# A change to a kernel

A Trainium2 kernel in raw Bass for eight cores. Each change is traced through the code before it is run; then its result is given, and at the end why.

## The inputs

The reference program's inputs, by name, type and shape, before any split over the cores:

~~~text
L0_attn_a_x: float32 [16, 1024, 256]
L0_attn_a_Wq: float32 [256, 128]
L0_attn_a_bq: float32 [128]
L0_attn_a_Wk: float32 [256, 128]
L0_attn_a_bk: float32 [128]
L0_attn_a_Wv: float32 [256, 128]
L0_attn_a_bv: float32 [128]
L0_attn_a_Wg: float32 [256, 128]
L0_attn_a_bg: float32 [128]
L0_attn_a_Wo: float32 [128, 256]
L0_attn_a_bo: float32 [256]
L0_attn_a_gamma: float32 [256]
L0_attn_a_beta: float32 [256]
L0_attn_b_conv_w: float32 [256, 1, 4]
L0_attn_b_conv_b: float32 [256]
L0_attn_b_Win: float32 [256, 80]
L0_attn_b_b_in: float32 [80]
L0_attn_b_Wout: float32 [16, 256]
L0_attn_b_b_out: float32 [256]
L0_attn_b_A_log: float32 [16]
L0_ffn_w_gate: float32 [704, 256]
L0_ffn_w_up: float32 [704, 256]
L0_ffn_w_down: float32 [256, 704]
~~~

## The kernel

This version passes the check below. Parts that the changes do not touch are left out, as marked.

~~~python
from contextlib import ExitStack
import concourse.bass as bass
from concourse import mybir
F32 = mybir.dt.float32
F16 = mybir.dt.float16
BF16 = mybir.dt.bfloat16
I32 = mybir.dt.int32
ALU = mybir.AluOpType
ACT = mybir.ActivationFunctionType
AX_X = mybir.AxisListType.X
P = 128
CORES = 8
QUADRANT = 32
LN_EPS = 1e-5
QBLOCK = 16
SCALE_FLOOR = 1e-12
MAGIC = 1.125 * 2.0 ** 22
NUDGE = 2.0 ** -22
X_LIFT, W_LIFT, H_LIFT = 2.0 ** 10, 2.0 ** 7, 2.0 ** -9
def chunks_of(count, size):
    return [(i, min(size, count - i)) for i in range(0, count, size)]
def live(n, count):
    return 0 <= n < count
class Programs:
    def __init__(self, span, sync, gpsimd, tensor, scalar, vector):
        self.span = span
        self.sync, self.gpsimd, self.tensor, self.scalar, self.vector = sync, gpsimd, tensor, scalar, vector
def broadcast(ap, shape):
    return ap.to_broadcast(list(shape))
class WeightQuantizer:
    GATE, UP, DOWN = range(3)
    def __init__(self, nc, ctx, ident, ident16, w_gate, w_up, w_down, gateT, upT, downT, downT_low, units, floors,
                 peak_bank, turn_banks):
        def sb(name, shape, dtype=F32):
            return ctx.enter_context(nc.sbuf_tensor(f"w_{name}", shape, dtype))
        def sem(name):
            return ctx.enter_context(nc.semaphore(f"w_{name}"))
# ... lines 38 to 66 left out
    def rows(self, j):
        t, k = self.jobs[j]
        return self.w[:, self.starts[j]:self.starts[j] + t * k]
    def blocks(self, tensor, j):
        t, k = self.jobs[j]
        start = self.starts[j] // QBLOCK
        return tensor[:, start:start + t * k // QBLOCK]
    def load_gate(self, sp):
        half, full = P // 2, self.full
        gate = self.rows(0).rearrange("p (m k) -> p m k", k=self.hidden)
        body = full * P
        sp.dma_start(gate[:, 0:full], self.w_gate[0:body].rearrange("(m p) k -> p m k", p=P)).then_inc(self.loaded[0], 16)
        sp.dma_start(gate[0:half, full], self.w_gate[body:self.inter]).then_inc(self.loaded[0], 16)
        sp.dma_start(gate[half:P, full], self.w_up[0:half]).then_inc(self.loaded[0], 16)
    def load_others(self, sp):
        sp.dma_start(self.rows(1).rearrange("p (m k) -> p m k", k=self.hidden),
                     self.w_up[P // 2:self.inter].rearrange("(m p) k -> p m k", p=P)).then_inc(self.loaded[1], 16)
        sp.dma_start(self.rows(2).rearrange("p (m k) -> p m k", k=self.inter),
                     self.w_down.rearrange("(m p) k -> p m k", p=P)).then_inc(self.loaded[2], 16)
    SCALE_STEPS = 3
# ... lines 87 to 100 left out
    def peaks_on_vector(self, dve):
        nc, half = self.nc, P // 2
        dve.wait_ge(self.scaled, self.SCALE_STEPS * 3)
        per_tile = self.hidden // QBLOCK
        middle = self.full * per_tile
        up_end = middle + (self.full + 1) * per_tile
        for column, part, first, end in ((self.GATE, slice(0, half), 0, middle + per_tile), (self.GATE, slice(half, P), 0, middle),
                                         (self.UP, slice(0, half), middle + per_tile, up_end), (self.UP, slice(half, P), middle, up_end),
                                         (self.DOWN, slice(0, P), up_end, self.scale.shape[1])):
            nc.vector.tensor_reduce(self.peaks[part, column:column + 1], self.scale[part, first:end], AX_X,
                                    ALU.max).then_inc(self.peaked, 1)
    PEAKED = 6
    def peaks_on_tensor(self, pe):
        pe.wait_ge(self.peaked, self.PEAKED)
        self.nc.tensor.transpose(self.peaks_ps, self.peaks[:], self.ident[:]).then_inc(self.peaks_turned, 1)
    def powers_on_vector(self, dve):
        nc = self.nc
        dve.wait_ge(self.peaks_turned, 1)
        nc.vector.tensor_reduce(self.peak[:], self.peaks_ps, AX_X, ALU.max).then_inc(self.peak_ready, 1)
        dve.wait_ge(self.peak_ready, 1)
        nc.vector.tensor_scalar(self.peak_bits[:], self.peak[:].bitcast(I32), 0x7F800000, None,
                                ALU.bitwise_and).then_inc(self.peak_ready, 1)
    def powers_on_tensor(self, pe):
        pe.wait_ge(self.peak_ready, 2)
        self.nc.tensor.matmul(self.unit_ps, broadcast(self.peak_bits[:].bitcast(F32), [3, P]), self.ident[0:3, 0:3],
                              start=True, stop=True).then_inc(self.unit_spread, 1)
    LIFTED = 12
    def lifts_on_vector(self, dve):
        nc, unit, inv_unit, units, products, ready = self.nc, self.unit, self.inv_unit, self.units, self.products, self.lift_ready
        IB, XB = self.inter // QBLOCK, self.hidden // QBLOCK
# ... lines 131 to 148 left out
    def multiply_on_pool(self, pool, j):
        t, k = self.jobs[j]
        blocks = t * k // QBLOCK
        pool.wait_ge(self.inverse_ready, j + 1)
        if j >= 2:
            pool.wait_ge(self.quantized, j - 1)
        self.nc.gpsimd.tensor_tensor(self.t[:, j % 2, 0:t * k].rearrange("p (b e) -> p b e", e=QBLOCK),
                                     self.rows(j).rearrange("p (b e) -> p b e", e=QBLOCK),
                                     broadcast(self.blocks(self.inverse, j).unsqueeze(2), [P, blocks, QBLOCK]),
                                     ALU.mult).then_inc(self.t_ready, 1)
    def magnitude_on_scalar(self, act, j):
        t, k = self.jobs[j]
        act.wait_ge(self.t_ready, j + 1)
        if j >= 1:
            act.wait_ge(self.quantized, j)
        self.nc.scalar.activation(self.magic[:, 0:t * k], self.t[:, j % 2, 0:t * k], ACT.Abs, scale=MAGIC).then_inc(self.magic_ready, 1)
# ... lines 165 to 190 left out
    def turn_rounds(self):
        rounds = []
        row_tiles = [(0, m) for m in range(self.full + 1)] + [(1, m) for m in range(self.full)]
        edge = self.inter
        for first, count in chunks_of(len(row_tiles), 4):
            for c in range(self.hidden // P):
                turns = [(self.rows(j)[:, m * self.hidden + c * P:m * self.hidden + (c + 1) * P], slice(i * P, (i + 1) * P))
                         for i, (j, m) in enumerate(row_tiles[first:first + count])]
                leaves = []
                for weight, dest, lo, hi in ((self.GATE, self.gateT, 0, edge), (self.UP, self.upT, edge, 2 * edge)):
                    begin, end = max(lo, first * P), min(hi, (first + count) * P)
                    if begin < end:
                        parts = [dest[:, o, c, begin - lo:end - lo] for o in range(2)]
                        leaves.append((weight, slice(begin - first * P, end - first * P), *parts))
                rounds.append((turns, max(j for j, _ in row_tiles[first:first + count]) + 1, leaves))
        D = self.hidden
        for first, count in chunks_of(self.downT.shape[1], 2):
            turns = []
            for c in range(first, first + count):
                at = (c - first) * D
                for i in range(D // P):
                    cols = slice(at + i * P, at + (i + 1) * P)
                    turns.append((self.down[:, i, c * P:(c + 1) * P], cols))
            rounds.append((turns, 3, [(self.DOWN, slice(0, count * D), self.downT[:, first:first + count],
                                       self.downT_low[:, first:first + count])]))
        return rounds
    def highs_through(self, r):
        return sum(len(leaves) for _, _, leaves in self.rounds[:r + 1])
    def lows_through(self, r):
        return self.highs_through(r)
    def bank(self, r):
        return self.turn_banks[:, r % self.turn_banks.shape[1]]
    def shaped(self, ap, like):
        return ap if len(like.shape) == 2 else ap.rearrange("p (a b) -> p a b", b=like.shape[2])
    def turn_on_tensor(self, pe, r):
        turns, jobs, _ = self.rounds[r]
        pe.wait_ge(self.quantized, jobs)
        before = r - self.turn_banks.shape[1]
        if before >= 0:
            pe.wait_ge(self.high_ready, self.highs_through(before))
            pe.wait_ge(self.low_ready, self.lows_through(before))
        for source, cols in turns:
            last = self.nc.tensor.transpose(self.bank(r)[:, cols], source, self.ident[:])
        last.then_inc(self.turned, 1)
    def high_on_scalar(self, act, r):
        act.wait_ge(self.turned, r + 1)
        act.wait_ge(self.lift_ready, self.LIFTED)
        for weight, cols, high, _ in self.rounds[r][2]:
            self.nc.scalar.activation(high, self.shaped(self.bank(r)[:, cols], high), ACT.Identity,
                                      scale=self.lift[:, weight:weight + 1]).then_inc(self.high_ready, 1)
    def low_on_vector(self, dve, r):
        leaves = self.rounds[r][2]
        dve.wait_ge(self.high_ready, self.highs_through(r))
        for weight, cols, high, low in leaves:
            self.nc.vector.scalar_tensor_tensor(low, self.shaped(self.bank(r)[:, cols], high), self.lift[:, weight:weight + 1], high,
                                                ALU.mult, ALU.subtract).then_inc(self.low_ready, 1)
def idle_products(nc, zeros, out, count):
    for _ in range(count):
        nc.tensor.matmul(out, zeros[:, 0:out.shape[0]], zeros[:], start=True, stop=True)
def gated_attention(nc, ctx, banks, zeros, ident, level_masks, load_ident, load_masks, load_state_space, later_loads, quantizer_of, x_in, x_res, Wq, bq, Wk, bk, Wv, bv, Wg, bg, Wo, bo, gamma, beta):
    batches, seq, D = x_in.shape
    S = Wq.shape[1]
    T = 4
    G = T * P
    groups = batches * seq // G
    per_batch = seq // G
    DC = D // P
    BASE = 32
    SMALL = 6
    HALVES = 2
    LEVELS = 8 * HALVES
    STEPS = 8 * HALVES
    assert S == P and per_batch == 2
    def sb(name, shape):
        return ctx.enter_context(nc.sbuf_tensor(name, shape, F32))
    def sem(name):
        return ctx.enter_context(nc.semaphore(name))
    w_qkg = sb("w_qkg", [P, 3, DC, S])
    w_v = sb("w_v", [P, DC, S])
    w_o = sb("w_o", [P, D])
    b_qkg = sb("b_qkg", [P, 3])
    bv_all = sb("bv_all", [P, S])
    bo_all = sb("bo_all", [P, D])
    gamma_all = sb("gamma_all", [P, D])
    beta_all = sb("beta_all", [P, D])
    minus_half, eps = sb("minus_half", [P, T]), sb("eps", [P, T])
    bn, ybn = sb("bn", [P, T, 6]), sb("ybn", [P, T, 6])
    x_mv = sb("x_mv", [P, 2, T, 2])
    x_rstd = sb("x_rstd", [P, 2, T])
    x_shift = sb("x_shift", [P, 2, T])
    minus_one = sb("minus_one", [P, T])
    y_mv = sb("y_mv", [P, T, 2])
    y_rstd, y_shift = sb("y_rstd", [P, T]), sb("y_shift", [P, T])
    norm = sb("norm", [P, T, D])
    residual = sb("residual", [P, 2, T, D])
    normT = sb("normT", [P, DC, G])
    qk = sb("qk", [P, 2, 2, G])
    g = sb("g", [P, 2, G])
    total = sb("total", [P, G])
    v = sb("v", [P, 2, T, S])
    masked = sb("masked", [P, SMALL, T, BASE])
    diagonal = sb("diagonal", [P, T, BASE])
    scoresT = sb("scoresT", [P, T, P])
    keys = sb("keys", [P, T, S])
    state = sb("state", [P, 2 * T, S])
    outT = keys[:].rearrange("p t s -> p (t s)")
    y = sb("y", [P, T, D])
    small_ps = banks[:, 0:2].rearrange("p b c -> p (b c)")
    off_ps = banks[:, 2].rearrange("p (t c) -> p t c", t=T)
    y_ps, proj_ps = banks[:, 3:5], banks[:, 5:8]
    keys_ps = out_ps = y_ps[:, 0, :]
    update_ps = y_ps[:, 1, :]
    idle_keys_ps, idle_update_ps = keys_ps[:, 0:2 * P], update_ps[:, 0:2 * P]
    zeros_ready = sem("zeros_ready")
    ident_in, masks_in, weights_in, biases_in, bo_in, beta_in, output_in, later_in = (
        sem("ident_in"), sem("masks_in"), sem("a_weights_in"), sem("a_biases_in"), sem("bo_in"), sem("beta_in"),
        sem("a_output_in"), sem("later_in"))
    x_loaded = [sem(f"x_loaded{i}") for i in range(2)]
    constants = sem("a_constants")
    bn_ready, x_stats, x_rstd_ready, norm_ready = sem("bn_ready"), sem("x_stats"), sem("x_rstd_ready"), sem("norm_ready")
    x_eps_ready, y_eps_ready = sem("x_eps_ready"), sem("y_eps_ready")
    x_shift_ready = sem("x_shift_ready")
    normT_done, normT_ready = sem("normT_done"), sem("normT_ready")
    q_done, k_done, g_done, v_done = sem("q_done"), sem("k_done"), sem("g_done"), sem("v_done")
    q_ready, k_ready, g_ready, v_ready = sem("q_ready"), sem("k_ready"), sem("g_ready"), sem("v_ready")
    level_done, decay_ready = sem("level_done"), sem("decay_ready")
    masked_ready, diagonal_ready = sem("masked_ready"), sem("diagonal_ready")
    off_ready, scores_ready = sem("off_ready"), sem("scores_ready")
    keys_done, keys_ready, update_done, state_ready = sem("keys_done"), sem("keys_ready"), sem("update_done"), sem("state_ready")
    out_done, outT_ready, y_done, y_ready = sem("out_done"), sem("outT_ready"), sem("y_done"), sem("y_ready")
    ybn_ready, y_stats, y_rstd_ready, z_ready = sem("ybn_ready"), sem("y_stats"), sem("y_rstd_ready"), sem("z_ready")
    y_shift_ready, scaled_ready = sem("y_shift_ready"), sem("scaled_ready")
    beta_ready, bo_ready, x1_ready = sem("beta_ready"), sem("bo_ready"), sem("x1_ready")
    x_view = x_in.rearrange("b (h t p) d -> (b h) p t d", t=T, p=P)
    tot = [g]
    at = 0
    for i in range(1, 8):
        n = G >> i
        tot.append(total[:, at:at + n])
        at += n
    quantizer = quantizer_of(ctx, update_ps, proj_ps)
    PLACES = 4
    ALL = (0, 1, 2)
    turn_places = [(groups, place) for place in range(PLACES)]
    rounds = len(quantizer.rounds)
    MULTIPLY_STEP, MAGNITUDE_STEP, ROUND_STEP = [0, 1, 3], [1, 2, 3], [1, 2, 3]
    BETA_STEP = [1, 2, 4, 4]
    MIDDLE = 4
    def rounds_at(k, place):
        if (k, place) not in turn_places:
            return ()
        i = turn_places.index((k, place))
        return range(i * rounds // len(turn_places), (i + 1) * rounds // len(turn_places))
    START_IDLE = 56
    LEVEL_IDLE = {(0, 1, 0): 16, (0, 5, 0): 20, (0, 7, 1): 4, (1, 7, 1): 4, (2, 7, 1): 4,
                  (3, 5, 0): 10, (3, 6, 1): 10, (3, 7, 1): 6}
    KEYS_IDLE, TURNED_IDLE, SCORES_IDLE, OUT_IDLE = [3, 3, 3, 12], 4, [4, 4, 4, 1], [0, 0, 0, 14]
    span = (-1, groups + 2)
    WEIGHTS, BIASES, OUTPUT = 16 * 4, 16 * 4, 16 * 2
    def tile(n, t):
        return x_res[:, bass.ds(n * T + t, 1), :].rearrange("p o d -> p (o d)")
    def sync(sp):
        def load(n, i):
            sp.dma_start(x_res[:, bass.ds(n * T, T), :], x_view[bass.ds(n, 1)].rearrange("o p t d -> p (o t) d")
                         ).then_inc(x_loaded[i], 16)
        load(0, 0)
        load_ident(sp, ident_in)
        for i, w in enumerate((Wq, Wk, Wg)):
            sp.dma_start(w_qkg[:, i], w.rearrange("(c p) s -> p c s", p=P)).then_inc(weights_in, 16)
        sp.dma_start(w_v[:], Wv.rearrange("(c p) s -> p c s", p=P)).then_inc(weights_in, 16)
        for i, b in enumerate((bq, bk, bg)):
            sp.dma_start(b_qkg[:, i:i + 1], b.rearrange("(p o) -> p o", o=1)).then_inc(biases_in, 16)
        sp.dma_start(bv_all[:], bv.partition_broadcast(P)).then_inc(biases_in, 16)
        sp.dma_start(bo_all[:], bo.partition_broadcast(P)).then_inc(bo_in, 16)
        load(1, 1)
        quantizer.load_gate(sp)
        load_masks(sp, masks_in)
        sp.dma_start(beta_all[:], beta.partition_broadcast(P)).then_inc(beta_in, 16)
        quantizer.load_others(sp)
        sp.dma_start(w_o[:], Wo).then_inc(output_in, 16)
        sp.dma_start(gamma_all[:], gamma.partition_broadcast(P)).then_inc(output_in, 16)
        for pair in range(1, groups // 2):
            for i in range(2):
                sp.wait_ge(x_loaded[i], pair * 16)
                load(pair * 2 + i, i)
        load_state_space(sp, later_in)
    def gpsimd(pool):
        nc.gpsimd.memset(zeros[:], 0.0).then_inc(zeros_ready, 1)
        nc.gpsimd.memset(minus_half[:], -0.5).then_inc(constants, 1)
        nc.gpsimd.memset(eps[:], LN_EPS).then_inc(constants, 1)
        nc.gpsimd.memset(minus_one[:], -1.0).then_inc(constants, 1)
        nc.gpsimd.memset(scoresT[:], 0.0).then_inc(constants, 1)
        pool.wait_ge(constants, 4)
        def add_bo(n, p):
            if n == 0:
                pool.wait_ge(bo_in, 16)
            pool.wait_ge(norm_ready, n + 1)
            if n >= 2:
                pool.wait_ge(y_ready, n - 1)
            nc.gpsimd.tensor_tensor(residual[:, p], norm[:], broadcast(bo_all[:].unsqueeze(1), [P, T, D]),
                                    ALU.add).then_inc(bo_ready, 1)
        def add_beta(n):
            if n == 0:
                pool.wait_ge(beta_in, 16)
            pool.wait_ge(norm_ready, n + 1)
            xn = x_res[:, bass.ds(n * T, T), :]
            nc.gpsimd.tensor_tensor(xn, xn, broadcast(beta_all[:].unsqueeze(1), [P, T, D]),
                                    ALU.add).then_inc(beta_ready, 1)
        def step(k, p, parts=ALL):
            if k == 0:
                add_bo(k, p)
            if live(k - 1, groups):
                pool.wait_ge(decay_ready, STEPS * (k - 1) + HALVES * MIDDLE)
                if k in BETA_STEP:
                    add_beta(BETA_STEP.index(k))
                elif k in MULTIPLY_STEP:
                    quantizer.multiply_on_pool(pool, MULTIPLY_STEP.index(k))
            if 1 in parts and live(k - 2, groups):
                n = k - 2
                pool.wait_ge(y_stats, n + 1)
                if n >= 1:
                    pool.wait_ge(z_ready, n)
                nc.gpsimd.tensor_tensor(y_rstd[:], y_mv[:, :, 1], eps[:], ALU.add).then_inc(y_eps_ready, 1)
                nc.gpsimd.tensor_tensor(y_shift[:], y_mv[:, :, 0], minus_one[:], ALU.mult).then_inc(y_eps_ready, 1)
                pool.wait_ge(y_eps_ready, 2 * n + 2)
                nc.gpsimd.tensor_tensor(y_rstd[:], y_rstd[:], minus_half[:], ALU.pow).then_inc(y_rstd_ready, 1)
                pool.wait_ge(y_rstd_ready, n + 1)
                nc.gpsimd.tensor_tensor(y_shift[:], y_shift[:], y_rstd[:], ALU.mult).then_inc(y_shift_ready, 1)
            if live(k + 1, groups):
                pool.wait_ge(x_stats, k + 2)
                if k >= 1:
                    pool.wait_ge(norm_ready, k)
                rstd = x_rstd[:, 1 - p]
                shift = x_shift[:, 1 - p]
                nc.gpsimd.tensor_tensor(rstd, x_mv[:, 1 - p, :, 1], eps[:], ALU.add).then_inc(x_eps_ready, 1)
                nc.gpsimd.tensor_tensor(shift, x_mv[:, 1 - p, :, 0], minus_one[:], ALU.mult).then_inc(x_eps_ready, 1)
                pool.wait_ge(x_eps_ready, 2 * k + 4)
                nc.gpsimd.tensor_tensor(rstd, rstd, minus_half[:], ALU.pow).then_inc(x_rstd_ready, 1)
                pool.wait_ge(x_rstd_ready, k + 2)
                nc.gpsimd.tensor_tensor(shift, shift, rstd, ALU.mult).then_inc(x_shift_ready, 1)
            if live(k - 1, groups):
                pool.wait_ge(decay_ready, STEPS * k)
            if k >= 1 and live(k, groups):
                add_bo(k, p)
            if k in MULTIPLY_STEP[:2]:
                quantizer.multiply_on_pool(pool, MULTIPLY_STEP.index(k))
            if 2 in parts and live(k - 2, groups):
                if k == 2:
                    pool.wait_ge(output_in, OUTPUT)
                pool.wait_ge(z_ready, k - 1)
                nc.gpsimd.tensor_tensor(y[:], y[:], broadcast(gamma_all[:].unsqueeze(1), [P, T, D]),
                                        ALU.mult).then_inc(scaled_ready, 1)
            if k == groups:
                add_beta(groups - 1)
        return step
    def tensor(pe):
        def level(n, p, i, half):
            if (n, i, half) in LEVEL_IDLE:
                if n >= 1:
                    pe.wait_ge(y_ready, n)
                idle_products(nc, zeros, idle_keys_ps, LEVEL_IDLE[n, i, half])
            if i == 0:
                if half == 0:
                    pe.wait_ge(q_ready, n + 1)
                    pe.wait_ge(k_ready, n + 1)
                    if n >= 1:
                        pe.wait_ge(masked_ready, n)
            else:
                pe.wait_ge(decay_ready, STEPS * n + HALVES * (i - 1) + half + 1)
            if i == SMALL and half == 0 and n >= 1:
                pe.wait_ge(off_ready, n)
            qn, kn = qk[:, p, 0], qk[:, p, 1]
            for c in range(half * T // HALVES, (half + 1) * T // HALVES):
                if i < SMALL:
                    for b in range(P // BASE):
                        t0 = c * P + b * BASE
                        last = nc.tensor.matmul(
                            small_ps[b * BASE:(b + 1) * BASE, (i * T + c) * BASE:(i * T + c + 1) * BASE],
                            kn[:, t0:t0 + BASE], qn[:, t0:t0 + BASE], start=True, stop=True)
                else:
                    m = 1 << (i - 1)
                    for b in range(P // (2 * m)):
                        j0, t0 = 2 * m * b, 2 * m * b + m
                        last = nc.tensor.matmul(off_ps[j0:j0 + m, c, t0:t0 + m],
                                                kn[:, c * P + j0:c * P + j0 + m],
                                                qn[:, c * P + t0:c * P + t0 + m], start=True, stop=True)
            last.then_inc(level_done, 1)
        def y_product(n):
            if n == 0:
                pe.wait_ge(output_in, OUTPUT)
                pe.wait_ge(quantizer.lift_ready, 1)
            pe.wait_ge(state_ready, T * n + T)
            idle_products(nc, zeros, idle_update_ps, OUT_IDLE[n])
            pe.wait_ge(outT_ready, n + 1)
            for t in range(T):
                last = nc.tensor.matmul(y_ps[:, t // 2, (t % 2) * D:(t % 2 + 1) * D],
                                        outT[:, t * P:(t + 1) * P], w_o[:], start=True, stop=True)
            last.then_inc(y_done, 1)
        def transposes(n, p, c):
            if c == 0:
                pe.wait_ge(norm_ready, n + 1)
            if n >= 1:
                pe.wait_ge(k_ready if c == 0 else g_ready, n)
            for t in range(T):
                last = nc.tensor.transpose(proj_ps[:, c, t * P:(t + 1) * P],
                                           norm[:, t, c * P:(c + 1) * P], ident[:])
            last.then_inc(normT_done, 1)
        def project(which, bank, c, done):
            last = nc.tensor.matmul(proj_ps[:, bank, :], w_qkg[:, which, c], normT[:, c],
                                    start=c == 0, stop=c == DC - 1)
            if c == DC - 1:
                last.then_inc(done, 1)
        def v_product(tiles, n, final):
            for t in tiles:
                for c in range(DC):
                    last = nc.tensor.matmul(proj_ps[:, 2, t * S:(t + 1) * S], normT[:, c, t * P:(t + 1) * P],
                                            w_v[:, c], start=c == 0, stop=c == DC - 1)
            if final:
                last.then_inc(v_done, 1)
        def turn(k, place):
            for i in rounds_at(k, place):
                if i == 0:
                    pe.wait_ge(k_ready, groups)
                    pe.wait_ge(g_ready, groups)
                    pe.wait_ge(v_ready, groups)
                quantizer.turn_on_tensor(pe, i)
        def step(k, p, parts=ALL):
            a, b = live(k, groups), live(k - 1, groups)
            n, r = k - 1, 1 - p
            if k == 0:
                pe.wait_ge(zeros_ready, 1)
                idle_products(nc, zeros, idle_keys_ps, START_IDLE)
                pe.wait_ge(ident_in, 16)
            if b:
# ... lines 525 to 557 left out
            if b:
                if n >= 1:
                    pe.wait_ge(y_ready, n)
                idle_products(nc, zeros, idle_keys_ps, KEYS_IDLE[n])
                pe.wait_ge(decay_ready, STEPS * n + STEPS)
                if n >= 1:
# ... lines 564 to 567 left out
            if b:
                idle_products(nc, zeros, idle_update_ps, TURNED_IDLE)
                pe.wait_ge(keys_ready, n + 1)
                for c in range(T):
# ... lines 572 to 574 left out
            if b:
                idle_products(nc, zeros, idle_keys_ps, SCORES_IDLE[n])
                pe.wait_ge(scores_ready, n + 1)
                for c in range(T):
# ... lines 579 to 593 left out
        def high_parts(k, place):
            for i in rounds_at(k, place):
                quantizer.high_on_scalar(act, i)
# ... lines 597 to 686 left out
            def decays(i):
                if b:
                    decay(n, r, i, 0)
                    decay(n, r, i, 1)
            def low_parts(place):
                for i in rounds_at(k, place):
                    quantizer.low_on_vector(dve, i)
            def round_part(part):
                if k in ROUND_STEP:
                    quantizer.round_on_vector(dve, ROUND_STEP.index(k), part)
                low_parts(part)
# ... lines 698 to 780 left out
            if b:
                dve.wait_ge(update_done, n + 1)
                dve.wait_ge(decay_ready, STEPS * n + STEPS)
                for t in range(T):
                    update = update_ps[:, t * S:(t + 1) * S]
                    leaving = state[:, (r * T + t + 1) % (2 * T)]
                    if n >= 1 or t:
                        dve.wait_ge(state_ready, T * n + t)
                    if r == 0 and t == 0:
                        last = nc.vector.tensor_copy(leaving, update)
                    else:
                        last = nc.vector.scalar_tensor_tensor(leaving, state[:, r * T + t], tot[7][:, t:t + 1], update,
                                                              ALU.mult, ALU.add)
                    last.then_inc(state_ready, 1)
            if k == 1:
                quantizer.powers_on_vector(dve)
        return step
    programs = Programs(span, sync, gpsimd, tensor, scalar, vector)
    programs.ALL, programs.groups, programs.group_tiles, programs.quantizer = ALL, groups, T, quantizer
    programs.later_in, programs.later_loads = later_in, later_loads
    programs.x1_ready, programs.y_ready = x1_ready, y_ready
    programs.masked_ready, programs.off_ready = masked_ready, off_ready
    return programs
class StateSpaceWeights:
    KINDS = 3
    def __init__(self, nc, ctx, conv_w, Win, A_log, Wout):
        def sb(what, shape):
            return ctx.enter_context(nc.sbuf_tensor(f"s_{what}", shape, F32))
        D, self.taps = conv_w.shape[0], conv_w.shape[2]
        self.N = A_log.shape[0]
        self.DC = D // P
        self.E = (Win.shape[1] - self.N) // 2 // self.N
        self.rows = (self.KINDS - 1) * QUADRANT + self.N
        assert self.E == 2
        self.w_in, self.w_mean = sb("w_in", [P, self.DC, Win.shape[1]]), sb("w_mean", [P, self.DC, self.rows])
        self.tap, self.conv_b = sb("tap", [P, self.DC, self.taps]), sb("conv_b", [P, self.DC])
        self.b_pair, self.b_mean = sb("b_pair", [self.N, self.KINDS, self.E]), sb("b_mean", [self.N, self.KINDS])
        self.a_log = sb("a_log", [self.N, 1])
        self.w_out = sb("w_out", [self.N + 1, D])
        self.loads = 6 + self.DC + self.E
    def load(self, sp, loaded, conv_w, conv_b, Win, b_in, Wout, b_out, A_log):
        N, E = self.N, self.E
        sp.dma_start(self.w_in[:], Win.rearrange("(c p) n -> p c n", p=P)).then_inc(loaded, 16)
        sp.dma_start(self.tap[:], conv_w.rearrange("(c p) o k -> p c (o k)", p=P)).then_inc(loaded, 16)
        for c in range(self.DC):
            sp.dma_start(self.conv_b[:, c:c + 1], conv_b[c * P:(c + 1) * P].rearrange("(p o) -> p o", o=1)).then_inc(loaded, 16)
        for i in range(E):
            sp.dma_start(self.b_pair[:, 0, i:i + 1], b_in[0:N].rearrange("(n o) -> n o", o=1)).then_inc(loaded, 16)
        sp.dma_start(self.b_pair[:, 1:], b_in[N:].rearrange("(k n e) -> n k e", n=N, e=E)).then_inc(loaded, 16)
        sp.dma_start(self.a_log[:], A_log.rearrange("(n o) -> n o", o=1)).then_inc(loaded, 16)
        sp.dma_start(self.w_out[0:N], Wout).then_inc(loaded, 16)
        sp.dma_start(self.w_out[N:N + 1], b_out.rearrange("(o d) -> o d", o=1)).then_inc(loaded, 16)
def feed_forwards_and_state_space(nc, ctx, banks, zeros, before, ident, ident16, x_res, gateT, upT, downT, downT_low, units, floors, ssm, seq, out_view):
    tiles, D = x_res.shape[1], x_res.shape[2]
    inter = gateT.shape[3]
    DC = D // P
    half = inter // 2
    XB, HB = D // QBLOCK, inter // QBLOCK
    B = HB + XB
    W = inter + D
    HC = 2 * inter // P
    HT_FIRST = 8
    whole = inter // P
    rest = inter - whole * P
    assert 2 * rest == P
    BANK = banks.shape[2]
    edge = inter - BANK
    H_BEHIND, Y_BEHIND = 3, 6
    STORE = 2
    GAP = 3
    turns = 2 * tiles + GAP
    N, TAPS, rows = ssm.N, ssm.taps, ssm.rows
    LEFT = (TAPS - 1) // 2
    RIGHT = TAPS - 1 - LEFT
    per_seq = seq // P
    sequences = tiles // per_seq
    HALF = seq // 2
    per_half = HALF // P
    FLAT = 1e-4
    DELTA, B_ROWS, C_ROWS = (slice(kind * QUADRANT, kind * QUADRANT + N) for kind in range(3))
    last_tile = [s * per_seq + (per_half if h == 0 else per_seq - 1) for s in range(sequences) for h in range(2)]
    START = [tile + Y_BEHIND + 2 + later for tile, later in zip(last_tile, (0, 1, 0, 1))]
    PROJECT_STEP = START
    TAP_STEP = [step - 1 for step in PROJECT_STEP]
    LOG_STEP = [step + 1 for step in PROJECT_STEP]
    SOFT_STEP = [step + 1 for step in LOG_STEP]
    SCAN_STEP = [step + 1 for step in SOFT_STEP]
    PAIRS = per_half // 2
    PAIR_STEP = [step + 1 + i for step in SCAN_STEP for i in range(PAIRS)]
    def sb(what, shape, dtype=F32):
        return ctx.enter_context(nc.sbuf_tensor(f"f_{what}", shape, dtype))
    def sem(what):
        return ctx.enter_context(nc.semaphore(f"f_{what}"))
    row_sum, mean, squares = sb("row_sum", [P, 2]), sb("mean", [P, 2]), sb("squares", [P, 2])
    rstd, shift, unused = sb("rstd", [P, 2]), sb("shift", [P, 2]), sb("unused", [P, 2, D])
    root = sb("root", [P, 2])
    minus_half, eps = units[:, 3:4], units[:, 4:5]
    t_all, magic, total = sb("t", [P, 2, W]), sb("magic", [P, W]), sb("total", [P, W])
    on_grid = sb("on_grid", [P, W], F16)
    scale, inverse = sb("scale", [P, 2, B]), sb("inverse", [P, B])
    high, low = sb("high", [P, 2, B, 2], BF16), sb("low", [P, 2, B, 2], F16)
    parts = sb("parts", [P, 2, 2, W], F16)
    xT = sb("xT", [P, 2, 2 * DC, P], F16)
    hT_two = (sb("hT", [P, HC, P], F16),
              before.quantizer.magic[:, 0:HC * P // 2].bitcast(F16).rearrange("p (c t) -> p c t", t=P))
    silu = sb("silu", [P, 2, inter])
    both_ps = banks[:, 0:3].rearrange("p b c -> p (b c)")
    gate_ps, up_ps = both_ps[:, 0:inter], both_ps[:, 3 * BANK - inter:3 * BANK]
    hT_ps = banks[:, 7].bitcast(F16).rearrange("p (c t) -> p c t", t=P)
    y_ps = banks[:, 6, 0:D]
    xT_s_ps = banks[:, 5]
    xT_ps = xT_s_ps[:, 0:DC * P].bitcast(F16).rearrange("p (c t) -> p c t", t=P)
    s_T_ps = xT_s_ps[:, DC * P:2 * DC * P].rearrange("p (c t) -> p c t", t=P)
    s_bn, s_mv, s_rstd = sb("s_bn", [P, 6]), sb("s_mv", [P, 2, 2]), sb("s_rstd", [P, 2])
    s_shift = sb("s_shift", [P, 2])
    s_eps, s_minus_one = sb("s_eps", [P, 1]), sb("s_minus_one", [P, 1])
    s_norm = sb("s_norm", [P, 2, D])
    s_normT = sb("s_normT", [P, sequences, DC, LEFT + seq + RIGHT])
    s_conv = sb("s_conv", [P, 2, DC, HALF])
    soft, decay, taylor, b_bar = (before.quantizer.w[0:N, i * HALF:(i + 1) * HALF] for i in range(4))
    state = before.quantizer.w[0:N, 4 * HALF:6 * HALF].rearrange("n (h l) -> n h l", h=2)
    gated = sb("gated", [N + 1, HALF])
    a, flat, a_neg, a_inv, a_flat, not_flat = (sb(w, [N, 1]) for w in ("a", "flat", "a_neg", "a_inv", "a_flat", "not_flat"))
    square_scale, square_bias, flat_rest = sb("square_scale", [N, 1]), sb("square_bias", [N, 1]), sb("flat_rest", [N, 1])
    b_neg, decay_bias = sb("b_neg", [N, 1]), sb("decay_bias", [N, 1])
    idle_ps = banks[3 * QUADRANT:, 3, 0:2 * P]
    s_ps, pair_ps = banks[0:rows, 3], banks[:, 4].rearrange("p (t d) -> p t d", t=2)
    sum_ready, mean_ready, squares_ready, var_ready, root_ready, shift_ready, norm_ready = (
        sem("sum_ready"), sem("mean_ready"), sem("squares_ready"), sem("var_ready"), sem("root_ready"),
        sem("shift_ready"), sem("norm_ready"))
    peaks, scale_ready, inverse_ready = sem("peaks"), sem("scale_ready"), sem("inverse_ready")
    high_ready, split_ready = sem("high_ready"), sem("split_ready")
    t_ready, magic_ready, summed, rounded, parts_ready = (
        sem("t_ready"), sem("magic_ready"), sem("summed"), sem("rounded"), sem("parts_ready"))
    xT_done, xT_ready = sem("xT_done"), sem("xT_ready")
    gate_done, up_done, silu_ready, h_ready = sem("gate_done"), sem("up_done"), sem("silu_ready"), sem("h_ready")
    hT_done, hT_ready, y_done, y_added = sem("hT_done"), sem("hT_ready"), sem("y_done"), sem("y_added")
    stored = sem("stored")
    s_cleared, s_w_step, s_w_ready, s_a_ready, s_a_step, s_bias_step = (
        sem("s_cleared"), sem("s_w_step"), sem("s_w_ready"), sem("s_a_ready"), sem("s_a_step"),
        sem("s_bias_step"))
    s_bn_ready, s_stats, s_eps_ready, s_rstd_ready, s_shift_ready, s_norm_ready = (
        sem("s_bn_ready"), sem("s_stats"), sem("s_eps_ready"), sem("s_rstd_ready"), sem("s_shift_ready"), sem("s_norm_ready"))
    s_T_done, s_normT_ready, tap_ready, conv_step = (
        sem("s_T_done"), sem("s_normT_ready"), sem("tap_ready"), sem("conv_step"))
    projected, evacuated, exp_ready, log_ready, soft_ready, decay_ready, taylor_ready = (
        sem("projected"), sem("evacuated"), sem("exp_ready"), sem("log_ready"), sem("soft_ready"),
        sem("decay_ready"), sem("taylor_ready"))
    scan_step, gated_ready, pair_done, pair_added = (
        sem("scan_step"), sem("gated_ready"), sem("pair_done"), sem("pair_added"))
    PARTS_IDLE = {3: 8, 18: 12}
    GATE_IDLE = {1: 18, 2: 7, 10: 6, 12: 12, 13: 9, 14: 10, 19: 4, 20: 34, 21: 26, 22: 4, 24: 9, 25: 12}
    NORM_IDLE = {16: 12, 17: 5, 18: 2}
    FIRST_H_IDLE = {16: 3, 17: 3, 18: 10, 35: 7, 36: 7, 37: 7}
    LAST_H_IDLE = {16: 5, 17: 5, 18: 3, 35: 3, 36: 4, 37: 3}
    span = (-3, turns + Y_BEHIND - 1)
    CLEARED = 7
    W_STEPS, A_STEPS, BIAS_STEPS = 5, 11, 3
    FOLDS = (TAPS - 1) * DC
    SCAN_STEPS = 4
    def live(n):
        return 0 <= n < tiles or tiles + GAP <= n < turns
    def through(n):
        return max(0, min(n + 1, tiles)) + max(0, min(n + 1, turns) - tiles - GAP)
    def slot_live(k):
        return live(k) or live(k - H_BEHIND)
    def slots_through(k):
        return sum(slot_live(i) for i in range(k + 1))
    def wait_some(eng, semaphore, count):
        if count > 0:
            eng.wait_ge(semaphore, count)
    def tile_of(n):
        return n if n < tiles else n - tiles - GAP
    def x_tile(i):
        return x_res[:, i, :]
    def tile(n):
        return x_tile(tile_of(n))
    def slot_blocks(slot):
        return slice(0 if live(slot - H_BEHIND) else HB, B if live(slot) else HB)
    def slot_cols(slot):
        return slice(0 if live(slot - H_BEHIND) else inter, W if live(slot) else inter)
    def by_block(ap):
        return ap.rearrange("p (b e) -> p b e", e=QBLOCK)
    def by_pair(ap):
        return ap.rearrange("p (b f e) -> p b f e", f=QBLOCK // 2, e=2)
    def head_tile(k, behind):
        i = k - Y_BEHIND - behind
        return i if 0 <= i < tiles else None
    def heads_before(k):
        return max(0, min(k - Y_BEHIND - 1, tiles))
    def half_cols(u):
        return HALF - (u % 2)
    def sync(sp):
        for j in range(tiles // STORE):
            sp.wait_ge(y_added, tiles + j * STORE + STORE)
            sp.dma_start(out_view[j], x_res[:, j * STORE:(j + 1) * STORE, :]).then_inc(stored, 16)
        sp.wait_ge(stored, 16 * (tiles // STORE))
    def gpsimd(pool):
        nc.gpsimd.memset(s_eps[:], LN_EPS).then_inc(s_cleared, 1)
        nc.gpsimd.memset(s_minus_one[:], -1.0).then_inc(s_cleared, 1)
        nc.gpsimd.memset(s_normT[:, :, :, 0:LEFT], 0.0).then_inc(s_cleared, 1)
        nc.gpsimd.memset(s_normT[:, :, :, LEFT + seq:], 0.0).then_inc(s_cleared, 1)
        nc.gpsimd.memset(s_conv[:, 1, :, HALF - 1:], 0.0).then_inc(s_cleared, 1)
        nc.gpsimd.memset(gated[:], 1.0).then_inc(s_cleared, 1)
        nc.gpsimd.memset(ssm.w_mean[:], 0.0).then_inc(s_cleared, 1)
        pool.wait_ge(s_cleared, CLEARED)
        def feed_forward(k):
            p = k % 2
            if slot_live(k):
                blocks, t = slot_blocks(k), by_block(t_all[:, p, slot_cols(k)])
                count = blocks.stop - blocks.start
                pool.wait_ge(inverse_ready, slots_through(k))
                nc.gpsimd.tensor_tensor(t, t, broadcast(inverse[:, blocks].unsqueeze(2), [P, count, QBLOCK]),
                                        ALU.mult).then_inc(t_ready, 1)
                pool.wait_ge(high_ready, slots_through(k))
                nc.gpsimd.tensor_tensor(low[:, p, blocks], broadcast(scale[:, p, blocks].unsqueeze(2), [P, count, 2]),
                                        high[:, p, blocks], ALU.subtract).then_inc(split_ready, 1)
            n = k + 2
            if live(n):
                pool.wait_ge(var_ready, through(n))
                here = slice(p, p + 1)
                nc.gpsimd.tensor_tensor(root[:, here], root[:, here], minus_half, ALU.pow).then_inc(root_ready, 1)
                pool.wait_ge(root_ready, through(n))
                wait_some(pool, norm_ready, through(n - 2))
                nc.gpsimd.tensor_tensor(rstd[:, here], root[:, here], s_minus_one[:], ALU.mult)
                nc.gpsimd.tensor_tensor(shift[:, here], mean[:, here], root[:, here], ALU.mult).then_inc(shift_ready, 1)
        def state_space_head(k):
            i = head_tile(k, 0)
            if i is not None:
                pool.wait_ge(s_stats, i + 1)
                wait_some(pool, s_norm_ready, i - 1)
                r, shift_of_s = s_rstd[:, i % 2:i % 2 + 1], s_shift[:, i % 2:i % 2 + 1]
                nc.gpsimd.tensor_tensor(r, s_mv[:, i % 2, 1:2], s_eps[:], ALU.add).then_inc(s_eps_ready, 1)
                pool.wait_ge(s_eps_ready, i + 1)
                nc.gpsimd.tensor_tensor(r, r, minus_half, ALU.pow).then_inc(s_rstd_ready, 1)
                pool.wait_ge(s_rstd_ready, i + 1)
                nc.gpsimd.tensor_scalar(shift_of_s, s_mv[:, i % 2, 0:1], r, -1.0, ALU.mult, ALU.mult).then_inc(s_shift_ready, 1)
        def step(k):
            if k == span[0]:
                pool.wait_ge(before.quantizer.lift_ready, before.quantizer.LIFTED)
            state_space_head(k)
            feed_forward(k)
        return step
    def tensor(pe):
        def transpose_h(n, first, last_chunk):
            sides = parts[:, (n + H_BEHIND) % 2]
            for c in range(first, min(last_chunk, 2 * whole)):
                o, at = c // whole, c % whole * P
                last = nc.tensor.transpose(hT_ps[:, c - first], sides[:, o, at:at + P], ident16[:])
            if last_chunk == HC:
                for o in range(2):
                    last = nc.tensor.transpose(hT_ps[o * rest:(o + 1) * rest, HC - 1 - first], sides[:, o, whole * P:inter],
                                               ident16[:])
            last.then_inc(hT_done, 1)
        def transpose_x(n):
            sides = parts[:, n % 2]
            for c in range(2 * DC):
                first = inter + c % DC * P
                last = nc.tensor.transpose(xT_ps[:, c], sides[:, c // DC, first:first + P], ident16[:])
            last.then_inc(xT_done, 1)
        def project(n, w, out, first, end):
            passes = [(c, 0, c % DC) for c in range(2 * DC)] + [(c, 1, c) for c in range(DC)]
            for j, (c, side, wc) in enumerate(passes):
                last = nc.tensor.matmul(out[:, first:end], xT[:, n % 2, c], w[:, side, wc, first:end],
                                        start=j == 0, stop=j == len(passes) - 1)
            return last
        def feed_forward(k):
            x, h = k - 2, k - 5
            if x == 0:
                pe.wait_ge(before.masked_ready, before.groups)
                pe.wait_ge(before.off_ready, before.groups)
                pe.wait_ge(before.quantizer.high_ready, before.quantizer.highs_through(before.quantizer.last))
                pe.wait_ge(before.quantizer.low_ready, before.quantizer.lows_through(before.quantizer.last))
            idle_products(nc, zeros, idle_ps, PARTS_IDLE.get(x, 0))
            if slot_live(x):
                pe.wait_ge(parts_ready, slots_through(x))
            if live(x):
                wait_some(pe, xT_ready, through(x - 1))
                wait_some(pe, s_normT_ready, heads_before(k))
                transpose_x(x)
            if live(h):
                wait_some(pe, hT_ready, 2 * through(h - 1))
                transpose_h(h, 0, HT_FIRST)
            if live(x):
                if x == 1:
                    pe.wait_ge(before.y_ready, before.groups)
                idle_products(nc, zeros, idle_ps, GATE_IDLE.get(x, 0))
                pe.wait_ge(xT_ready, through(x))
                wait_some(pe, silu_ready, through(x - 1))
                project(x, gateT, gate_ps, 0, BANK)
                wait_some(pe, h_ready, through(x - 1))
                state_space_transpose(k)
                project(x, gateT, gate_ps, BANK, inter)
                project(x, upT, up_ps, 0, edge).then_inc(gate_done, 1)
            else:
                idle_products(nc, zeros, idle_ps, NORM_IDLE.get(x, 0))
                state_space_transpose(k)
            if live(h):
                idle_products(nc, zeros, idle_ps, FIRST_H_IDLE.get(x, 0))
                pe.wait_ge(hT_ready, 2 * through(h) - 1)
                transpose_h(h, HT_FIRST, HC)
            if live(x):
# ... lines 1083 to 1097 left out
        def state_space_pair(k):
            if k in PAIR_STEP:
                j = PAIR_STEP.index(k)
                pe.wait_ge(gated_ready, j // PAIRS + 1)
                wait_some(pe, pair_added, j)
                for t in range(2):
                    first = ((j % PAIRS) * 2 + t) * P
                    last = nc.tensor.matmul(pair_ps[:, t], gated[:, first:first + P], ssm.w_out[:],
                                            start=True, stop=True)
                last.then_inc(pair_done, 1)
        def state_space_transpose(k):
            i = head_tile(k, 1)
            if i is not None:
                pe.wait_ge(s_norm_ready, i + 1)
                wait_some(pe, s_normT_ready, i)
                wait_some(pe, xT_ready, through(k - 2))
                for c in range(DC):
                    last = nc.tensor.transpose(s_T_ps[:, c], s_norm[:, i % 2, c * P:(c + 1) * P], ident[:])
                last.then_inc(s_T_done, 1)
# ... lines 1117 to 1128 left out
        def step(k):
            feed_forward(k)
# ... lines 1131 to 1195 left out
        def row_sums(n):
            if live(n):
                if n < tiles:
                    act.wait_ge(before.x1_ready, n // before.group_tiles + 1)
                else:
                    act.wait_ge(pair_added, tile_of(n) // 2 + 1)
                wait_some(act, mean_ready, through(n - 2))
                wait_some(act, sum_ready, through(n - 1))
                nc.scalar.activation(unused[:, 0], tile(n), ACT.Identity,
                                     accum_out=row_sum[:, n % 2:n % 2 + 1]).then_inc(sum_ready, 1)
        def state_space_normalize(k):
            i = head_tile(k, 0)
            if i is not None:
                act.wait_ge(s_shift_ready, i + 1)
                wait_some(act, s_T_done, i - 1)
                nc.scalar.activation(s_norm[:, i % 2], x_tile(i), ACT.Identity, scale=s_rstd[:, i % 2:i % 2 + 1],
                                     bias=s_shift[:, i % 2:i % 2 + 1]).then_inc(s_norm_ready, 1)
        def state_space_projections(k):
            if k in LOG_STEP:
                u = LOG_STEP.index(k)
                act.wait_ge(projected, u + 1)
                wait_some(act, soft_ready, u)
                wait_some(act, taylor_ready, u)
                nc.scalar.activation(soft, s_ps[DELTA], ACT.Abs, bias=ssm.b_mean[:, 0:1]).then_inc(evacuated, 1)
        def state_space_logarithms(k):
            if k in LOG_STEP:
                u = LOG_STEP.index(k)
                nc.scalar.preload_act_table_set("natural_log_exp_and_others")
                act.wait_ge(evacuated, u + 1)
                nc.scalar.activation(soft, soft, ACT.Exp, scale=-1.0).then_inc(exp_ready, 1)
                act.wait_ge(exp_ready, u + 1)
                nc.scalar.activation(soft, soft, ACT.Ln, bias=1.0).then_inc(log_ready, 1)
        def state_space_decays(k):
            if k in SOFT_STEP:
                u = SOFT_STEP.index(k)
                act.wait_ge(soft_ready, u + 1)
                act.wait_ge(s_a_step, A_STEPS)
                act.wait_ge(s_bias_step, BIAS_STEPS)
                wait_some(act, gated_ready, u)
                nc.scalar.activation(decay, soft, ACT.Exp, scale=a_neg[:], bias=decay_bias[:]).then_inc(decay_ready, 1)
                nc.scalar.activation(taylor, soft, ACT.Square, scale=square_scale[:], bias=square_bias[:]).then_inc(taylor_ready, 1)
        def first_tap(k):
            if k in TAP_STEP:
                u = TAP_STEP.index(k)
                s, h, cols = u // 2, u % 2, half_cols(u)
                act.wait_ge(s_normT_ready, last_tile[u] + 1)
                wait_some(act, projected, u - 1)
                for c in range(DC):
                    nc.scalar.activation(s_conv[:, h, c, 0:cols], s_normT[:, s, c, h * HALF:h * HALF + cols], ACT.Identity,
                                         scale=ssm.tap[:, c, 0:1], bias=ssm.conv_b[:, c:c + 1]).then_inc(tap_ready, 1)
        def state_space_evict(k):
            i = head_tile(k, 1)
            if i is not None:
                if i == 0:
                    act.wait_ge(s_cleared, CLEARED)
                act.wait_ge(s_T_done, i + 1)
                s, first = i // per_seq, LEFT + (i % per_seq) * P
                nc.scalar.activation(s_normT[:, s, :, first:first + P], s_T_ps, ACT.Identity).then_inc(s_normT_ready, 1)
        def step(k):
            if k == span[0]:
                act.wait_ge(before.later_in, before.later_loads)
                nc.scalar.activation(a[:], ssm.a_log[:], ACT.Exp).then_inc(s_a_ready, 1)
            feed_forward(k)
            state_space_normalize(k)
            first_tap(k)
# ... lines 1261 to 1388 left out
        def scale_inputs(k):
            if k in SOFT_STEP:
                u = SOFT_STEP.index(k)
                dve.wait_ge(decay_ready, u + 1)
                nc.vector.tensor_scalar(b_bar, decay, 1.0, a_inv[:], ALU.subtract, ALU.mult).then_inc(scan_step, 1)
# ... lines 1394 to 1410 left out
        def step(k):
            feed_forward(k)
            if k == 0:
                coefficients()
            if k == 1:
                weights()
            scale_inputs(k)
        return step
    return Programs(span, sync, gpsimd, tensor, scalar, vector)
def hybrid_block(nc, inputs, level_masks_in, ident_in, out):
# ... lines 1421 to 1425 left out
    with ExitStack() as ctx:
        x_res = ctx.enter_context(nc.sbuf_tensor("x_res", [P, tiles, D], F32))
        ident = ctx.enter_context(nc.sbuf_tensor("ident_sb", [P, P], F32))
        ident16 = ctx.enter_context(nc.sbuf_tensor("ident16", [P, P], F16))
        zeros = ctx.enter_context(nc.sbuf_tensor("zeros", [P, 2 * P], F16))
        gateT = ctx.enter_context(nc.sbuf_tensor("gateT", [P, 2, D // P, inter], F16))
        upT = ctx.enter_context(nc.sbuf_tensor("upT", [P, 2, D // P, inter], F16))
        downT = ctx.enter_context(nc.sbuf_tensor("downT", [P, -(-inter // P), D], F16))
        downT_low = ctx.enter_context(nc.sbuf_tensor("downT_low", [P, -(-inter // P), D], F16))
        units = ctx.enter_context(nc.sbuf_tensor("units", [P, 5], F32))
        floors = ctx.enter_context(nc.sbuf_tensor("floors", [P, (inter + D) // QBLOCK], F32))
        level_masks = ctx.enter_context(nc.sbuf_tensor("level_masks_sb", list(level_masks_in.shape), F32))
# ... lines 1438 to 1441 left out
        def quantizer_of(inner, peak_bank, turn_banks):
            return WeightQuantizer(nc, inner, ident, ident16, inputs["L0_ffn_w_gate"], inputs["L0_ffn_w_up"],
                                   inputs["L0_ffn_w_down"], *parts, peak_bank, turn_banks)
        def load_ident(sp, loaded):
            sp.dma_start(ident[:], ident_in).then_inc(loaded, 16)
        def load_masks(sp, loaded):
            sp.dma_start(level_masks[:], level_masks_in).then_inc(loaded, 16)
        def load_state_space(sp, loaded):
            ssm.load(sp, loaded, conv_w, conv_b, Win, b_in, Wout, b_out, A_log)
        banks = ctx.enter_context(nc.psum_tensor("banks", [P, 8, 512], F32))
# ... lines 1452 to 1456 left out
        BEFORE = (1, 4, 5, 6, 7)
# ... lines 1458 to 1462 left out
        def run(attend, forward):
            for layer, k, parts in turns:
                if layer == "attention":
                    attend(k, k % 2, parts)
                else:
                    forward(k)
        with nc.Block() as block:
            @block.sync
            def _(sp):
                attention.sync(sp)
                layers.sync(sp)
            @block.gpsimd
            def _(pool):
                run(attention.gpsimd(pool), layers.gpsimd(pool))
            @block.tensor
            def _(pe):
                run(attention.tensor(pe), layers.tensor(pe))
            @block.scalar
            def _(act):
                run(attention.scalar(act), layers.scalar(act))
            @block.vector
            def _(dve):
                run(attention.vector(dve), layers.vector(dve))
def level_mask_table(base=32):
    import numpy as np
    key, query = np.arange(P)[:, None] % base, np.arange(base)[None, :]
    levels = [key == query]
    for m in (1, 2, 4, 8, 16):
        levels.append((key // (2 * m) == query // (2 * m)) & (key % (2 * m) < m) & (query % (2 * m) >= m))
    return np.ascontiguousarray(np.stack(levels, 1).astype(np.float32))
def kernel(**inputs):
# ... lines 1494 to 1503 left out
    for name in inputs:
        shape = (per_core,) + x.shape[1:] if name == x_name else arrays[name].shape
        args[name] = nc.dram_tensor(name, shape, F32, kind="ExternalInput").ap()
    arrays["level_masks"], arrays["identity"] = level_mask_table(), np.eye(P, dtype=np.float32)
    consts = [nc.dram_tensor(n, arrays[n].shape, F32, kind="ExternalInput").ap() for n in ("level_masks", "identity")]
    out = nc.dram_tensor("out", args[x_name].shape, F32, kind="ExternalOutput").ap()
# ... lines 1510 to 1514 left out
~~~

## The check

Each version is built for the chip and then run in the instruction-level simulator with its race detector on. The run must end, and the outputs must be finite and agree with the reference within bounds. A version can fail by a data race, a semaphore race, a deadlock, NaN or inf, wrong values, a read of memory that it has not written, or a refusal by the build. The simulator fills memory that was never written with NaN and refuses most reads of bytes that still belong to an earlier tile.

## Change 1, to the kernel above

~~~diff
--- before.py
+++ after.py
@@ -341,10 +341,10 @@
             return ()
         i = turn_places.index((k, place))
         return range(i * rounds // len(turn_places), (i + 1) * rounds // len(turn_places))
-    START_IDLE = 56
-    LEVEL_IDLE = {(0, 1, 0): 16, (0, 5, 0): 20, (0, 7, 1): 4, (1, 7, 1): 4, (2, 7, 1): 4,
+    START_IDLE = 62
+    LEVEL_IDLE = {(0, 1, 0): 26, (0, 5, 0): 26, (0, 7, 1): 4, (1, 7, 1): 4, (2, 7, 1): 4,
                   (3, 5, 0): 10, (3, 6, 1): 10, (3, 7, 1): 6}
-    KEYS_IDLE, TURNED_IDLE, SCORES_IDLE, OUT_IDLE = [3, 3, 3, 12], 4, [4, 4, 4, 1], [0, 0, 0, 14]
+    KEYS_IDLE, TURNED_IDLE, SCORES_IDLE, OUT_IDLE = [3, 3, 3, 20], 5, [7, 7, 7, 6], [0, 0, 0, 26]
     span = (-1, groups + 2)
     WEIGHTS, BIASES, OUTPUT = 16 * 4, 16 * 4, 16 * 2
     def tile(n, t):
@@ -928,8 +928,8 @@
         sem("decay_ready"), sem("taylor_ready"))
     scan_step, gated_ready, pair_done, pair_added = (
         sem("scan_step"), sem("gated_ready"), sem("pair_done"), sem("pair_added"))
-    PARTS_IDLE = {3: 8, 18: 12}
-    GATE_IDLE = {1: 18, 2: 7, 10: 6, 12: 12, 13: 9, 14: 10, 19: 4, 20: 34, 21: 26, 22: 4, 24: 9, 25: 12}
+    PARTS_IDLE = {1: 7, 3: 14, 14: 7, 18: 12, 22: 18}
+    GATE_IDLE = {1: 18, 2: 7, 10: 6, 12: 16, 13: 12, 14: 10, 19: 4, 20: 44, 21: 31, 22: 4, 24: 13, 25: 17}
     NORM_IDLE = {16: 12, 17: 5, 18: 2}
     FIRST_H_IDLE = {16: 3, 17: 3, 18: 10, 35: 7, 36: 7, 37: 7}
     LAST_H_IDLE = {16: 5, 17: 5, 18: 3, 35: 3, 36: 4, 37: 3}
~~~

### Trace

1. The hunks in order.
   - Attention: `START_IDLE` 56→62, and `LEVEL_IDLE` (0,1,0) 16→26 and (0,5,0) 20→26. Both go to `idle_keys_ps`, bank 3, columns 0 to 255.
   - `KEYS_IDLE[3]` 12→20 and `SCORES_IDLE` 4,4,4,1→7,7,7,6 go to bank 3. `TURNED_IDLE` 4→5 and `OUT_IDLE[3]` 14→26 go to `idle_update_ps`, bank 4.
   - Feed-forward: `PARTS_IDLE` gains keys 1, 14 and 22, and key 3 goes 8→14. `GATE_IDLE` grows at 12, 13, 20, 21, 24 and 25. All go to `idle_ps = banks[3 * QUADRANT:, 3, 0:2 * P]`.
   - No semaphore, shape or tag changes.

2. Operands. `idle_products` runs `nc.tensor.matmul(out, zeros[:, 0:out.shape[0]], zeros[:], start=True, stop=True)`. For `idle_ps` the output is 32 partitions by 256 fp32, 1 KiB of one 2 KiB bank. `zeros` is [P, 256] F16, set by `nc.gpsimd.memset(zeros[:], 0.0).then_inc(zeros_ready, 1)`, and PE waits for `zeros_ready` at k = 0. The operands are legal and written.

3. Attention trips. Do larger counts reach a new place? For k = 0, `START_IDLE` stays after `zeros_ready`. The two altered level entries have n = 0, before any y product. For n = 3, `KEYS_IDLE[3]` follows `pe.wait_ge(y_ready, n)`, so groups 0 to 2 have been read. Every altered attention entry was nonzero already, so these are repeats of an existing write behind the same wait, and none carries an increment. The repeats are adjacent on PE, and the Trainium skill's TensorE page says matmuls start and complete in program order. No new pair of accesses appears.

4. `OUT_IDLE[3]`: `pe.wait_ge(state_ready, T * n + T)` gives 16 for n = 3, so all four updates in bank 4 have been consumed by the vector `state_ready` instructions. Twenty-six products in bank 4 sit behind that wait, before `y_product` writes `y_ps`. Closed.

5. `GATE_IDLE` and late `PARTS_IDLE` against `s_ps = banks[0:rows, 3]`. Can a product at x = 14 or 22 collide with a state-space evacuation of bank 3? `rows` is 64 + N. The C slice starts at partition 64 and kinds are spaced by `QUADRANT`, so with N at most 32 it ends by partition 96. `idle_ps` starts at partition 96, the fourth quadrant. The Trainium skill's PSUM page says that different quadrants of one bank may be accessed together, and that a starting matmul clears bits only in the quadrants it writes. x = 3, 14 and 22 are clear of this reader.

6. `PARTS_IDLE[1]`: 7. Previously `.get(1, 0)` gave 0, so this is a new place. Order on PE for x = 1 (k = 3):
   - `idle_products(nc, zeros, idle_ps, PARTS_IDLE.get(x, 0))`, now seven writes to bank 3, partitions 96 to 127;
   - `pe.wait_ge(parts_ready, slots_through(x))`;
   - `transpose_x(1)`;
   - `if x == 1: pe.wait_ge(before.y_ready, before.groups)`;
   - `GATE_IDLE[1]`, 18 products in the same place.

   The wait for `y_ready` ≥ 4 that guarded the first feed-forward writes of bank 3 now comes after seven of them.

7. Who still uses bank 3? Attention has `y_ps = banks[:, 3:5]`, and `y_product(3)` writes all 128 partitions of it for t = 0 and 1. Its reader raises `y_ready` to 4. Attention's printed PE waits on `y_ready` use n = k − 1, at most 3, so they cover groups 0 to 2 only.

8. Does an earlier PE wait order that read? At x = 0 PE waits for `masked_ready`, `off_ready`, and the quantizer's `high_ready` and `low_ready`. None counts the last y evacuation. `parts_ready` ≥ 1 and `xT_ready` ≥ 1 follow from tile 0, whose `row_sums` needs `x1_ready` ≥ 1, the first attention group only. No printed data chain from group 3's y reaches them.

9. Could queue order supply the edge? If the engine reading y also evicts `xT` later in its program, `xT_ready` ≥ 1 would imply the read. The y evacuation, the `xT` evacuation and the turn interleaving are in left-out lines of `vector`, `scalar`, `feed_forward` and `hybrid_block`. This possibility stays open. In the printed lines the only edge for group 3's read is the wait at x = 1.

10. Consequence: a TensorE write and another engine's read meet in bank 3, quadrant 3, at the same addresses. The PSUM page names this a bank collision, and zeros could also replace y before it is read. The x = 0 step writes gate and up into banks 0 to 2 and `xT` into bank 5, so it needed no y wait. x = 1 does need it now, earlier than it stands.

11. Weighing: attention counts and later idle entries close. The fault is the seven products hoisted above `pe.wait_ge(before.y_ready, before.groups)`. No deadlock arises, since no wait or increment moved. The forecast is a data race on bank 3, tempered by a possible unseen queue-order edge.

Verdict before the run: it fails with a data race (chance of passing: 30 in 100).

### Result

The version failed with a data race.

~~~text
PsumBankConflict: PSUM bank conflict (core 0): PE WRITE(banks) and the earlier DVE READ(banks) both use PSUM bank 3, partitions 96-127, and nothing orders them: the earlier instruction is DVE instruction #304 and engine PE is only synchronized with DVE instructions through #293.
Prior Instruction I-6294 : DVE TensorTensor wait:S[bo_ready]>=4 out=[dt.float32@y_set:[[1024, 128], [1, 1024]]] in=[dt.float32@banks_set+1536:[[4096, 128], [1, 1024]], dt.float32@residual_set+1024:[[2048, 128], [1, 1024]]] op=AluOpType.add  update:S[y_ready]++1
Current Instruction I-1774 :  PE Matmult out=[dt.float32@banks_set+394752:[[4096, 32], [1, 256]]] in=[dt.float16@zeros_set:[[256, 128], [1, 256]], dt.float16@zeros_set:[[256, 128], [1, 32]]] start_tensor_calc=True stop_tensor_calc=True tile_size=(128, 32) tile_position=(0, 96) 
~~~

## Trying a fix

Steps 6, 7 and 10 found this: PE's write to bank 3, partitions 96-127, meets DVE #304, the read raising `y_ready`, while PE knows DVE only through #293. The seven products need a bank whose readers PE already awaited: bank 5, without hoisting a wait into left-out DVE order.

~~~diff
--- before.py
+++ after.py
@@ -1052,5 +1052,6 @@
                 pe.wait_ge(before.quantizer.high_ready, before.quantizer.highs_through(before.quantizer.last))
                 pe.wait_ge(before.quantizer.low_ready, before.quantizer.lows_through(before.quantizer.last))
-            idle_products(nc, zeros, idle_ps, PARTS_IDLE.get(x, 0))
+            parts_idle_ps = banks[3 * QUADRANT:, 5, 0:2 * P] if x == 1 else idle_ps
+            idle_products(nc, zeros, parts_idle_ps, PARTS_IDLE.get(x, 0))
             if slot_live(x):
                 pe.wait_ge(parts_ready, slots_through(x))
~~~

At x = 0 PE already waited for `xT_ready` ≥ 1, so tile 0's eviction of bank 5 is ordered. `transpose_x(1)` then overwrites the same columns, and no state-space head uses the bank yet. No wait moves, so no deadlock is added. The remaining risk is a left-out reader of bank 5 that only `parts_ready` orders, or a later fault hidden by the first. Both look small. Chance of passing: 88 in 100.

The patched version passed the check.

The run confirms that the seven x = 1 products no longer conflict in bank 3 and that bank 5 raised no new report; the patched version was not run on a chip. The patch cures the fault and adds no wait. It gives up nothing of the change's counts, only the single target bank for the feed-forward fillers. Placing the seven products behind the `y_ready` wait would also order them, but after `transpose_x(1)`.

## Why change 1 failed

The deciding rule is in the message and on the Trainium skill's PSUM page: a TensorE write and a VectorE access to one bank and quadrant need an order. Before the change `PARTS_IDLE.get(1, 0)` gave 0, so the first feed-forward idle write to bank 3 was `GATE_IDLE[1]`, behind the `y_ready` wait. On a chip an overlap raises `PSUM_COLLISION` and can spoil the read, and a write landing first overwrites part of y, columns 0 to 255 of bank 3 in partitions 96 to 127, with zeros. Whether the timing lets them meet was not tried.

The trace in hindsight. The forecast was right. Step 6 decided it by listing the seven products before the `y_ready` wait, and step 7 supplied the reader. Both hold.

Step 9 left open whether queue order through left-out lines supplied the edge. The message settles that it did not. Steps 3 to 5 closed the other enlarged counts, and the patched version keeps them. The trace named no second fault.

To carry over. When a filler matmul count goes from zero to nonzero at one step of a table, find the first wait that releases its PSUM bank and quadrant from the preceding phase, and check that the filler is issued after it. Raising a count that was already nonzero at the same place is a different case.
